# A change to a kernel

A Trainium2 kernel in raw Bass. Each change is traced through the code before it is run; then its result is given, and at the end why.

## The inputs

From the reference program:

~~~python
kernel_name = 'mk_lm_tower_d4_tok_ids1024_r4_bbac9d'
~~~

The reference program's inputs, by name, type and shape:

~~~text
x: int32 [8, 256]
L0_tok_weight: float32 [50257, 256]
L0_attn_ln1_g: float32 [256]
L0_attn_ln1_b: float32 [256]
L0_attn_ln2_g: float32 [256]
L0_attn_ln2_b: float32 [256]
L0_attn_Wr: float32 [256, 256]
L0_attn_Ww: float32 [256, 256]
L0_attn_Wk: float32 [256, 256]
L0_attn_Wv: float32 [256, 256]
L0_attn_Wo: float32 [256, 256]
L0_attn_time_decay: float32 [256]
L0_attn_time_first: float32 [256]
L0_attn_Wkey: float32 [1024, 256]
L0_attn_Wval: float32 [256, 1024]
L0_attn_Wrec: float32 [256, 256]
L0_ffn_gate_w: float32 [8, 256]
L0_ffn_w1: float32 [8, 256, 256]
L0_ffn_w2: float32 [8, 256, 256]
L0_ffn_w3: float32 [8, 256, 256]
L0_ffn_sw1: float32 [256, 256]
L0_ffn_sw2: float32 [256, 256]
L0_ffn_sw3: float32 [256, 256]
L0_ffn_expert_bias: float32 [8]
L1_attn_c_attn_w: float32 [768, 256]
L1_attn_c_attn_b: float32 [768]
L1_attn_q2l_w: float32 [32, 16]
L1_attn_q2l_b: float32 [32]
L1_attn_kv2l_w: float32 [32, 16]
L1_attn_kv2l_b: float32 [32]
L1_attn_l2o_w: float32 [16, 32]
L1_attn_l2o_b: float32 [16]
L1_attn_wqk_w: float32 [32, 32]
L1_attn_wqk_b: float32 [32]
L1_attn_cproj_w: float32 [256, 256]
L1_attn_cproj_b: float32 [256]
L1_ffn_router_w: float32 [256, 8]
L1_ffn_w_in: float32 [8, 256, 256]
L1_ffn_b_in: float32 [8, 256]
L1_ffn_w_out: float32 [8, 256, 256]
L1_ffn_b_out: float32 [8, 256]
L2_attn_Wq: float32 [256, 256]
L2_attn_bq: float32 [256]
L2_attn_Wk: float32 [256, 256]
L2_attn_bk: float32 [256]
L2_attn_Wv: float32 [256, 256]
L2_attn_bv: float32 [256]
L2_attn_Wo: float32 [256, 256]
L2_attn_bo: float32 [256]
L2_attn_idx_k: int32 [40]
L2_ffn_w_g: float32 [8, 256]
L2_ffn_c_fc: float32 [8, 256, 1024]
L2_ffn_c_proj: float32 [8, 1024, 256]
L3_attn_Wq: float32 [256, 256]
L3_attn_bq: float32 [256]
L3_attn_Wk: float32 [256, 256]
L3_attn_bk: float32 [256]
L3_attn_Wv: float32 [256, 256]
L3_attn_bv: float32 [256]
L3_attn_Wo: float32 [256, 256]
L3_attn_bo: float32 [256]
L3_attn_decay_params: float32 [16, 2]
L3_attn_mix_weights: float32 [16, 2]
L3_ffn_w_gate: float32 [1024, 256]
L3_ffn_w_up: float32 [1024, 256]
L3_ffn_w_down: float32 [256, 1024]
~~~

## The kernel

This version passes the check below. Parts that the changes do not touch are left out, as marked.

~~~python
from contextlib import ExitStack
import numpy as np
import concourse.bass as bass
from concourse import mybir
F32 = mybir.dt.float32
BF16 = mybir.dt.bfloat16
I32 = mybir.dt.int32
U32 = mybir.dt.uint32
ALU = mybir.AluOpType
# ... lines 10 to 15 stand in the diff
B = 8
S = 256
ST = S // P
T = B * S
NT = T // P
LN_EPS = 1e-5
ROUND = 1.5 * 2.0 ** 23
class Shared:
    pass
class Signals:
    def __init__(self, nc):
        self.nc, self.held = nc, []
    def __call__(self, name):
        self.held.append(self.nc.alloc_semaphore(name))
        return self.held[-1]
    def __enter__(self):
        return self
    def __exit__(self, *failed):
        if not failed[0]:
            self.nc.clear_and_free_semaphores(self.held)
            self.nc.all_engine_barrier()
        return False
def bc(ap, shape):
    return ap.unsqueeze(1).broadcast_to(shape)
def row_ap(vec, parts=P):
    return vec.partition_broadcast(parts)
def col_ap(vec):
    return vec.rearrange("(c p) -> p c", p=P)
def kxn(w):
    return w.rearrange("(c p) n -> p c n", p=P)
def normed(v, src, out, stats, mv, rstd, var_sem, rstd_sem, count):
    for t in range(ST):
        v.bn_stats(stats[:, t, :], src(t))
    v.drain()
    for t in range(ST):
        v.bn_aggr(mv[:, t, :], stats[:, t, :])
    v.drain()
    v.tensor_scalar(mv[:, :, 1:2], mv[:, :, 1:2], LN_EPS, None, ALU.add).then_inc(var_sem, 1)
    v.wait_ge(rstd_sem, count)
    for t in range(ST):
        v.tensor_scalar(out[:, t, :], src(t), mv[:, t, 0:1], rstd[:, t, 0:1], ALU.subtract, ALU.mult)
    v.drain()
def rstd_of(g, sh, mv, rstd, var_sem, rstd_sem, count):
    g.wait_ge(var_sem, count)
    g.tensor_tensor(rstd[:], mv[:, :, 1:2], sh.minus_half[:], ALU.pow).then_inc(rstd_sem, 1)
def turn(pe, out, src, ident):
    for c in range(DC):
        for t in range(ST):
            last = pe.transpose(out[:, c, t * P:(t + 1) * P], src[:, t, c * P:(c + 1) * P], ident)
    return last
def project(pe, out, w, xT, m0, m=P):
    chunks = xT.shape[1]
    for c in range(chunks):
        last = pe.matmul(out, w[:, c, m0:m0 + m], xT[:, c, :], start=(c == 0), stop=(c == chunks - 1))
    return last
def project_rows(pe, out, xT, w, t):
    chunks = xT.shape[1]
    for c in range(chunks):
        last = pe.matmul(out, xT[:, c, t * P:(t + 1) * P], w[:, c, :], start=(c == 0), stop=(c == chunks - 1))
    return last
def setup_constants(nc, ctx, sh):
    sb = lambda name, shape, dt=F32: ctx.enter_context(nc.sbuf_tensor(name, shape, dt))
    sh.h = sb("h", [P, NT, D])
    sh.ident = sb("ident", [P, P])
    sh.identb = sb("identb", [P, P], BF16)
    sh.ones = sb("ones", [P, P])
    sh.above = sb("above", [P, P])
    sh.minus_half = sb("minus_half", [P, ST, 1])
    filled = nc.alloc_semaphore("filled")
    with nc.Block() as block:
        @block.gpsimd
        def _(g):
            g.memset(sh.ident[:], 0.0)
            g.memset(sh.identb[:], 0.0)
            g.memset(sh.ones[:], 1.0)
            g.memset(sh.above[:], 1.0)
            g.memset(sh.minus_half[:], -0.5)
            g.drain().then_inc(filled, 1)
            g.wait_ge(filled, 1)
            for m in (sh.ident, sh.identb):
# ... lines 96 to 811 left out
H = 16
# ... lines 813 to 912 left out
        for h in range(H):
            v.wait_ge(self.power_ready, N * h + 1)
            v.tensor_scalar(masks[:, h, :, :], powers[0][:], ex[:, h, 0:1], None, ALU.mult
                            ).then_inc(self.power_used, 1)
            v.wait_ge(self.power_ready, N * h + 2)
            v.wait_ge(self.power_used, N * h + 1)
            v.scalar_tensor_tensor(masks[:, h, :, :], powers[1][:], ex[:, h, 1:2], masks[:, h, :, :],
                                   ALU.mult, ALU.add).then_inc(self.power_used, 1)
def attention_weights(nc, ctx, name, kind):
    sb = lambda n, shape, dt=F32: ctx.enter_context(nc.sbuf_tensor(f"{name}_{n}", shape, dt))
    wt = Shared()
    wt.Wq, wt.Wk, wt.Wv, wt.Wo = (sb(n, [P, DC, D]) for n in ("Wq", "Wk", "Wv", "Wo"))
    wt.bq, wt.bk, wt.bo = sb("bq", [P, DC]), sb("bk", [P, DC]), sb("bo", [P, D])
    if kind == "latent":
        wt.bvf = sb("bvf", [P, DC])
        wt.bd_q, wt.bd_k, wt.bd_o = (sb(n, [P, 2, P]) for n in ("bd_q", "bd_k", "bd_o"))
        wt.bd_kv, wt.bd_qk = sb("bd_kv", [P, D]), sb("bd_qk", [P, P])
        wt.rot, wt.cos, wt.sin = sb("rot", [P, P]), sb("cos", [P, S]), sb("sin", [P, S])
        wt.bl_q, wt.bl_k, wt.bl_qk, wt.bl_o = (sb(n, [P, 1]) for n in ("bl_q", "bl_k", "bl_qk", "bl_o"))
        wt.bl_v = sb("bl_v", [P, LAT])
    else:
        wt.bv, wt.parity = sb("bv", [P, D]), sb("parity", [P, 2])
    if kind == "sparse":
        wt.idx_i, wt.bvc = sb("idx_i", [P, SAMPLES], I32), sb("bvc", [P, DC])
    return wt
def clear_attention(g, wt, kind, cleared):
    if kind == "latent":
        for t in (wt.bd_q, wt.bd_k, wt.bd_kv, wt.bd_o, wt.bd_qk):
            g.memset(t[:], 0.0)
    g.drain().then_inc(cleared, 1)
def load_attention(sp, wt, kind, w, cleared, came):
    def load(dst, src, **how):
        sp.dma_start(dst, src, **how).then_inc(came, 16)
        loads.append(dst)
    loads = []
    if kind == "latent":
        for i, t in enumerate((wt.Wq, wt.Wk, wt.Wv)):
            load(t[:], kxn(w["c_attn_w"])[:, :, i * D:(i + 1) * D])
        for i, t in enumerate((wt.bq, wt.bk, wt.bvf)):
            load(t[:], col_ap(w["c_attn_b"][i * D:(i + 1) * D]), allow_slow_non_contiguous=True)
        load(wt.Wo[:], kxn(w["cproj_w"]))
        load(wt.bo[:], row_ap(w["cproj_b"]))
        for t, n in ((wt.rot, "rot"), (wt.cos, "cos"), (wt.sin, "sin")):
            load(t[:], w[n])
        col = lambda x: x.rearrange("(l a) -> l a", a=1)
        for g in range(P // LAT):
            rows = slice(g * LAT, (g + 1) * LAT)
            for t, n in ((wt.bl_q, "q2l_b"), (wt.bl_k, "kv2l_b"), (wt.bl_qk, "wqk_b")):
                load(t[rows, :], col(w[n]))
        for g in range(P // HD):
            load(wt.bl_o[g * HD:(g + 1) * HD, :], col(w["l2o_b"]))
        load(wt.bl_v[:], row_ap(w["kv2l_b"]))
        sp.wait_ge(cleared, 1)
        for g in range(P // HD):
            f = slice(g * HD, (g + 1) * HD)
            lat = slice(g % 4 * LAT, (g % 4 + 1) * LAT)
            load(wt.bd_q[f, g // 4, lat], w["q2l_w"])
            load(wt.bd_k[f, g // 4, lat], w["kv2l_w"])
            load(wt.bd_kv[f, g * LAT:(g + 1) * LAT], w["kv2l_w"])
            load(wt.bd_o[lat, g // 4, f], w["l2o_w"])
        for g in range(P // LAT):
            lat = slice(g * LAT, (g + 1) * LAT)
            load(wt.bd_qk[lat, lat], w["wqk_w"])
    else:
        for t, n in ((wt.bq, "bq"), (wt.bk, "bk")):
            load(t[:], col_ap(w[n]), allow_slow_non_contiguous=True)
        for t, n in ((wt.Wq, "Wq"), (wt.Wk, "Wk"), (wt.Wv, "Wv"), (wt.Wo, "Wo")):
            load(t[:], kxn(w[n]))
        load(wt.bo[:], row_ap(w["bo"]))
        load(wt.bv[:], row_ap(w["bv"]))
        load(wt.parity[:], w["parity"])
    if kind == "sparse":
        load(wt.idx_i[:], row_ap(w["idx_k"]))
        load(wt.bvc[:], col_ap(w["bv"]), allow_slow_non_contiguous=True)
    sp.wait_ge(came, 16 * len(loads))
def attention(nc, sh, name, kind, wt, results, shared=False, masks=None, ternary=None):
    latent, sparse, decayed = kind == "latent", kind == "sparse", kind == "decay"
    V = LAT if latent else HD
    CC = H * V // P
    KEYS = [P * (t + 1) if latent else S for t in range(ST)]
# ... lines 993 to 999 stand in the diff
        ps = lambda n, shape, dt=F32: ctx.enter_context(nc.psum_tensor(f"{name}_{n}", shape, dt))
        sem = lambda n: signals(f"{name}_{n}")
        stats, mv, rstd = sb("stats", [P, ST, 6]), sb("mv", [P, ST, 2]), sb("rstd", [P, ST, 1])
        xn = sb("xn", [P, ST, D])
        xT = sb("xT", [P, DC, S])
        Wq, Wk, Wv, Wo, bq, bk, bo = wt.Wq, wt.Wk, wt.Wv, wt.Wo, wt.bq, wt.bk, wt.bo
        gathered = [sb(f"gathered{p}", [P, K * ST, D]) for p in range(2)]
        from_shared = [sb(f"from_shared{p}", [P, ST, D]) for p in range(2)] if shared else None
        pr = [sb(f"pr{i}", [P, SW]) for i in range(2)]
        prT = [sb(f"prT{i}", [P, SW]) for i in range(2)]
        negmax = sb("negmax", [P, H, ST])
        rsum = [sb(f"rsum{p}", [P, ST, H]) for p in range(2)]
        rden = sb("rden", [P, ST, H])
        rwide = sb("rwide", [P, ST, H, V])
        ctx_raw = sb("ctx_raw", [P, CC, S])
        cT = sb("cT", [P, CC, S])
        A, Bk, Dk = (ps(n, [P, 2, 512]) for n in ("A", "B", "D"))
        C = ps("C", [P, 2, 512])
        halves = lambda bank: bank.rearrange("p (a s) -> p a s", a=2)
        chunks4 = lambda t: t[:].rearrange("p b (a s) -> p (b a) s", a=2)
        D0, D1, C1 = halves(Dk[:, 0, :]), halves(Dk[:, 1, :]), halves(C[:, 1, :])
        c_ps = chunks4(C)[:, 0:CC, :]
        z = {n: sem(n) for n in (
            "gathered0", "gathered1", "shared0", "shared1", "added", "var", "rst", "xn_ready", "turned", "xT_ready", "q_ps", "k_ps", "v_ps", "q_ready", "k_ready",
            "v_ready", "s_ps", "neg_ready", "exp_ready", "pT_ps", "pT_ready_a", "pT_ready_v", "o_ps", "rden_ready", "rwide_ready", "r_ps",
            "ctx_read", "ctx_ready", "out_ps", "out_read", "consts")}
        if ternary:
            ternary.signals(signals)
        copies = [z["pT_ready_a" if on_act else "pT_ready_v"] for on_act in ACT_COPIES]
        copied_before = [ACT_COPIES[:h].count(ACT_COPIES[h]) for h in range(H)]
        if latent:
            qf, kf, vf = (sb(n, [P, DC, S]) for n in ("qf", "kf", "vf"))
            ql, kl, qr, t1, t2 = (sb(n, [P, 4, S]) for n in ("ql", "kl", "qr", "t1", "t2"))
            kr, qq = ([sb(f"{n}{p}", [P, 4, S]) for p in range(2)] for n in ("kr", "qq"))
            vl = [sb(f"vl{p}", [P, ST, H, LAT]) for p in range(2)]
            bvf, bd_q, bd_k, bd_kv, bd_o, bd_qk = wt.bvf, wt.bd_q, wt.bd_k, wt.bd_kv, wt.bd_o, wt.bd_qk
            rot, cos, sin = wt.rot, wt.cos, wt.sin
            bl_q, bl_k, bl_qk, bl_o, bl_v = wt.bl_q, wt.bl_k, wt.bl_qk, wt.bl_o, wt.bl_v
            mask = sb("mask", [P, SW])
            yT = sb("yT", [P, DC, S])
            z.update({n: sem(n) for n in (
                "ql_ps", "kl_ps", "vl_ps", "rq_ps", "rk_ps", "qk_ps", "vf_ready", "ql_ready",
                "kl_ready", "vl_ready", "qcos_ready", "kcos_ready", "qsin_ready", "ksin_ready", "qr_ready", "kr_ready",
                "qq_ready", "y_ps", "y_ready")})
            keys, qrows = kr, [qq, qq]
        else:
            qe, qo, kT = ([sb(f"{n}{p}", [P, DC, S]) for p in range(2)] for n in ("qe", "qo", "kT"))
            ve, vo = ([sb(f"{n}{p}", [P, ST, H // 2, 2, HD]) for p in range(2)] for n in ("ve", "vo"))
            bv, parity = wt.bv, wt.parity
            bqp = sb("bqp", [P, 2, DC])
            z.update({n: sem(n) for n in ("bqp_ready", "qo_ready")})
            keys, qrows = kT, [qe, qo]
        if latent or decayed:
            sm = [sb(f"sm{i}", [P, SW]) for i in range(2)]
        if sparse:
            idx_i, idx_f, neg_i = wt.idx_i, sb("idx_f", [P, SAMPLES]), sb("neg_i", [P, SAMPLES])
            tok = sb("tok", [P, ST])
            pick = sb("pick", [P, ST, SAMPLES])
            xsT, ksT = sb("xsT", [P, DC, SAMPLES]), sb("ksT", [P, DC, SAMPLES])
            qs = sb("qs", [P, DC, S])
            bqs = sb("bqs", [P, DC])
            kd = sb("kd", [P, DC, 8, SAMPLES])
            own = sb("own", [P, 8])
            headsel = sb("headsel", [H, D])
            smax, ssum = sb("smax", [P, ST, H]), sb("ssum", [P, ST, H])
            mwork, best8 = sb("mwork", [H, S]), sb("best8", [H, 8])
            mrow = [sb(f"mrow{p}", [H, S]) for p in range(2)]
            xsum = sb("xsum", [P, DC])
            bvc = wt.bvc
            meanT = [sb(f"meanT{p}", [P, 2, DC]) for p in range(2)]
            mpart = sb("mpart", [P, DC, S])
            z.update({n: sem(n) for n in (
                "iotas", "pick_ready", "xs_ps", "xs_ready", "ks_ps", "ks_ready", "kd_ready", "ss_ps", "ss_read",
                "stand_ready", "m_ps", "m_read", "rows_ready", "kept_ps", "kept_read", "mean_ps", "mean_ready")})
        def head_rows(h):
            if latent:
                return h // 4, (h % 4) * GROUP_ROWS, 0
            return h // 8, (h % 8) // 2 * GROUP_ROWS, h % 2
        def walk(engine, first, sequence, last):
            first()
# ... lines 1080 to 1085 left out
        with nc.Block() as block:
# ... lines 1087 to 1098 left out
            def _(g):
# ... lines 1100 to 1116 left out
                if sparse:
# ... lines 1118 to 1153 left out
            def _(pe):
# ... lines 1155 to 1161 left out
                def first_scores(b, p):
                    pe.wait_ge(z["qq_ready" if latent else "q_ready"], b + 1)
                    if sparse:
# ... lines 1165 to 1167 left out
                    scores(b, p, 0)
                def turn_probs(b, h):
                    pe.wait_ge(z["exp_ready"], b * H + h + 1)
                    for t in range(ST):
                        for kb in range(KEYS[t] // P):
                            at = t * P if kb == 0 else S + (t * P if not latent else 0)
                            last = pe.transpose(Bk[:, h % 2, at:at + P], pr[h % 2][:, SCOL[t] + kb * P:SCOL[t] + (kb + 1) * P],
                                                sh.ident[:])
                    last.then_inc(z["pT_ps"], 1)
                def values(b, p, h):
                    pe.wait_ge(copies[h], b * ACT_COPIES.count(ACT_COPIES[h]) + copied_before[h] + 1)
                    c, r, odd = head_rows(h)
                    out = c_ps[r:r + GROUP_ROWS, c, :]
                    for kb in range(ST):
                        v_ = vl[p][:, kb, h, :] if latent else (ve, vo)[odd][p][:, kb, h // 2, :, :].rearrange("p a d -> p (a d)")
                        q0 = S - P if latent and kb else 0
                        last = pe.matmul(out[:, q0:S], v_, prT[h % 2][:, kb * S:kb * S + S - q0],
                                         start=(kb == 0 and (latent or not odd)),
                                         stop=(kb == ST - 1 and (latent or odd == 1)))
                    if h == H - 1:
                        last.then_inc(z["o_ps"], 1)
                def prepare(b, p, step):
                    if step == 4:
                        pe.wait_ge(z["xn_ready"], b + 1)
                        turn(pe, D0, xn, sh.ident[:]).then_inc(z["turned"], 1)
                        if sparse:
                            for c in range(DC):
                                for t in range(ST):
                                    last = pe.matmul(D1[:, c, 0:SAMPLES], xn[:, t, c * P:(c + 1) * P], pick[:, t, :],
                                                     start=(t == 0), stop=(t == ST - 1))
                            last.then_inc(z["xs_ps"], 1)
                    if step == 5:
                        pe.wait_ge(z["xT_ready"], b + 1)
                        for c in range(DC):
                            last = project(pe, (D1 if latent else C1)[:, c, :], Wq, xT, c * P)
                        last.then_inc(z["q_ps"], 1)
                    if step == (5 if latent else 6):
                        for c in range(DC):
                            last = project(pe, D0[:, c, :], Wk, xT, c * P)
                        last.then_inc(z["k_ps"], 1)
                    if latent:
                        whole = chunks4(Dk)
                        if step == 6:
                            pe.wait_ge(z["q_ready"], b + 1)
                            for c in range(DC):
                                last = project(pe, D1[:, c, :], Wv, xT, c * P)
                            last.then_inc(z["v_ps"], 1)
                        for at, src, stat, ready, done in (
                                (7, qf, bd_q, ("k_ready", "vf_ready"), "ql_ps"), (8, kf, bd_k, ("ql_ready",), "kl_ps"),
                                (10, ql, rot, ("vl_ready",), "rq_ps"), (11, kl, rot, ("qsin_ready",), "rk_ps"),
                                (12, qr, bd_qk, ("qr_ready", "ksin_ready"), "qk_ps")):
                            if step == at:
                                for n in ready:
                                    pe.wait_ge(z[n], b + 1)
                                for j in range(4):
                                    blocks = stat in (bd_q, bd_k)
                                    last = pe.matmul(whole[:, j, :], stat[:, j % 2, :] if blocks else stat[:],
                                                     src[:, j // 2 if blocks else j, :], start=True, stop=True)
                                last.then_inc(z[done], 1)
                        if step == 9:
                            pe.wait_ge(z["kl_ready"], b + 1)
                            for t in range(ST):
                                for c in range(DC):
                                    last = pe.matmul(Dk[:, t, c * D:(c + 1) * D], vf[:, c, t * P:(t + 1) * P], bd_kv[:],
                                                     start=True, stop=True)
                            last.then_inc(z["vl_ps"], 1)
                        return
                    if step == 7:
                        if sparse:
                            pe.wait_ge(z["xs_ready"], b + 1)
                        for t in range(ST):
                            last = project_rows(pe, D1[:, t, :], xT, Wv, t)
                        last.then_inc(z["v_ps"], 1)
                    if sparse and step == 8:
                        pe.wait_ge(z["q_ready"], b + 1)
                        pe.wait_ge(z["qo_ready"], b + 1)
                        for c in range(DC):
                            project(pe, C1[:, c, 0:SAMPLES], Wk, xsT, c * P)
                        for c in range(DC):
                            for k in range(DC):
# ... lines 1248 to 1255 stand in the diff
                            pe.wait_ge(z["ss_read"], b * ST + 1)
                        else:
                            pe.wait_ge(z["k_ready"], b + 1)
                        for c in range(DC):
                            out = (Dk[:, 0, :], C[:, 1, :])[c] if t == 0 else (Dk[:, 1, :], Dk[:, 0, :])[c]
# ... lines 1261 to 1267 stand in the diff
                        last.then_inc(z["m_ps"], 1)
                def tail(b, p, step):
                    if step == LATE:
                        pe.wait_ge(z["rwide_ready"], b + 1)
                        for t in range(ST):
                            for c in range(CC):
                                last = pe.transpose(chunks4(Dk)[:, c, t * P:(t + 1) * P],
                                                    rwide[:, t, :, :].rearrange("p h v -> p (h v)")[:, c * P:(c + 1) * P],
                                                    sh.ident[:])
                        last.then_inc(z["r_ps"], 1)
                    if sparse and step == LATE:
                        pe.wait_ge(z["rows_ready"], b + 1)
                        for c in range(DC):
                            last = pe.matmul(D1[:, c, :], headsel[:, c * P:(c + 1) * P], mrow[p][:], start=True, stop=True)
                        last.then_inc(z["kept_ps"], 1)
                    if latent and step == LATE + 2:
                        pe.wait_ge(z["ctx_ready"], b + 1)
                        for c in range(DC):
                            for j in range(2):
                                last = pe.matmul(D0[:, c, :], bd_o[:, j, :], cT[:, 2 * c + j, :], start=(j == 0),
                                                 stop=(j == 1))
                        last.then_inc(z["y_ps"], 1)
                    if step == LATE + 3:
                        pe.wait_ge(z["y_ready" if latent else "ctx_ready"], b + 1)
                        for t in range(ST):
                            last = project_rows(pe, (D1 if latent else C1)[:, t, :], yT if latent else cT, Wo, t)
                        last.then_inc(z["out_ps"], 1)
                def sequence(b, p, before, after):
                    for h in range(H):
                        turn_probs(b, h)
                        if h + 2 < H:
                            scores(b, p, h + 2)
                        elif after and h + 2 == H:
                            first_scores(b + 1, 1 - p)
                        elif after:
                            scores(b + 1, 1 - p, 1)
                        if h >= 1:
                            if h == 1 and before:
                                pe.wait_ge(z["ctx_read"], b)
                            values(b, p, h - 1)
                        elif before:
                            values(b - 1, 1 - p, H - 1)
                        if before:
                            tail(b - 1, 1 - p, h)
                        if after:
                            if h == 5 and before:
                                pe.wait_ge(z["out_read"], b)
                            prepare(b + 1, 1 - p, h)
                        if ternary and not before and h == 12:
                            ternary.add_partitions(pe, sh.ones[:], C1[:, 0, 0:3])
                def first():
                    if sparse:
                        pe.wait_ge(z["pick_ready"], 1)
                    for step in range(H):
                        prepare(0, 0, step)
                    first_scores(0, 0)
                    scores(0, 0, 1)
                def last():
                    values(B - 1, 1, H - 1)
                    for step in range(H):
                        tail(B - 1, 1, step)
                walk(pe, first, sequence, last)
            @block.scalar
            def _(a):
                def exps(b, p, h):
                    a.wait_ge(z["neg_ready"], b * H + h + 1)
                    for t in range(ST):
                        cols = slice(SCOL[t], SCOL[t] + KEYS[t])
                        src = sm[h % 2][:, cols] if latent or decayed else A[:, h % 2, cols]
                        a.activation(pr[h % 2][:, cols], src, ACT.Exp, bias=negmax[:, h, t:t + 1],
                                     accum_out=rsum[p][:, t, h:h + 1])
                    a.drain().then_inc(z["exp_ready"], 1)
                def copy_turned(b, h):
                    a.wait_ge(z["pT_ps"], b * H + h + 1)
                    a.copy(prT[h % 2][:], Bk[:, h % 2, 0:SW]).then_inc(z["pT_ready_a"], 1)
                def prepare(b, p, step):
                    if step == 4:
                        a.wait_ge(z["turned"], b + 1)
                        if sparse:
                            for c in range(DC):
# ... lines 1348 to 1369 left out
                    if step == 5:
                        a.wait_ge(z["q_ps"], b + 1)
                        for i, q in enumerate((qe[p],) if sparse else (qe[p], qo[p])):
# ... lines 1373 to 1375 left out
                        if sparse:
# ... lines 1377 to 1385 left out
                    if sparse and step == 8:
# ... lines 1387 to 1422 left out
            def _(v):
# ... lines 1424 to 1435 left out
                            v.tensor_reduce(negmax[:, h, t:t + 1], src[:, SCOL[t]:SCOL[t] + KEYS[t]], AXX, ALU.max, negate=True)
                        v.drain().then_inc(z["neg_ready"], 1)
                    else:
                        v.tensor_reduce(negmax[:, h, :], src.rearrange("p (t k) -> p t k", t=ST), AXX, ALU.max,
                                        negate=True).then_inc(z["neg_ready"], 1)
                def copy_turned(b, h):
                    v.wait_ge(z["pT_ps"], b * H + h + 1)
                    v.tensor_copy(prT[h % 2][:], Bk[:, h % 2, 0:SW]).then_inc(z["pT_ready_v"], 1)
                def sum_samples(b, t):
                    v.wait_ge(z["ss_ps"], b * ST + t + 1)
                    for c in range(DC):
                        bank = (Dk[:, 0, :], C[:, 1, :])[c] if t == 0 else (Dk[:, 1, :], Dk[:, 0, :])[c]
                        src = bank[:, 0:8 * SAMPLES].rearrange("p (h u) -> p h u", u=SAMPLES)
                        v.tensor_reduce(smax[:, t, 8 * c:8 * c + 8], src, AXX, ALU.max)
                        v.tensor_reduce(ssum[:, t, 8 * c:8 * c + 8], src, AXX, ALU.add)
                    v.drain().then_inc(z["ss_read"], 1)
                def combine(b, p, k):
                    rows = lambda t: sh.h[:, ds(b * ST + t, 1), :]
                    if k == 0 and shared:
                        v.wait_ge(z[f"shared{p}"], b * 8 + (16 - 8 * p))
                        v.tensor_tensor(sh.h[:, ds(b * ST, ST), :], sh.h[:, ds(b * ST, ST), :], from_shared[p][:], ALU.add)
                        v.drain()
                    if k == 0:
                        each = 16 * K * ST
                        v.wait_ge(z[f"gathered{p}"], b * (each // 2) + (each - each // 2 * p))
                    for t in range(ST):
                        v.scalar_tensor_tensor(rows(t), gathered[p][:, k * ST + t:k * ST + t + 1, :],
                                               sh.weight[:, ds(b * ST + k * NT + t, 1)], rows(t), ALU.mult, ALU.add)
                    if k == K - 1:
                        v.drain().then_inc(z["added"], 1)
                    else:
                        v.drain()
                def prepare(b, p, step):
                    if step < K:
                        combine(b, p, step)
                    if step == 2:
                        for t in range(ST):
                            v.bn_stats(stats[:, t, :], sh.h[:, ds(b * ST + t, 1), :])
                        v.drain()
                        for t in range(ST):
                            v.bn_aggr(mv[:, t, :], stats[:, t, :])
                        v.drain()
                        v.tensor_scalar(mv[:, :, 1:2], mv[:, :, 1:2], LN_EPS, None, ALU.add).then_inc(z["var"], 1)
                    if step == 3:
                        v.wait_ge(z["rst"], b + 1)
                        for t in range(ST):
                            v.tensor_scalar(xn[:, t, :], sh.h[:, ds(b * ST + t, 1), :], mv[:, t, 0:1], rstd[:, t, 0:1],
                                            ALU.subtract, ALU.mult)
                        v.drain().then_inc(z["xn_ready"], 1)
                    if step == 7:
                        v.tensor_tensor(sh.h[:, ds(b * ST, ST), :], sh.h[:, ds(b * ST, ST), :], bc(bo[:], [P, ST, D]), ALU.add)
                        v.drain()
                    if latent:
                        if step == 10:
                            v.wait_ge(z["vl_ps"], b + 1)
                            v.tensor_tensor(vl[p][:].rearrange("p t h l -> p (t h) l"),
                                            Dk[:].rearrange("p a (h l) -> p (a h) l", l=LAT),
                                            bc(bl_v[:], [P, ST * H, LAT]), ALU.add).then_inc(z["vl_ready"], 1)
                        if step == 11:
                            v.wait_ge(z["rq_ps"], b + 1)
                            v.tensor_tensor(t2[:], chunks4(Dk), bc(sin[:], [P, 4, S]), ALU.mult).then_inc(z["qsin_ready"], 1)
                        if step == 12:
                            v.wait_ge(z["rk_ps"], b + 1)
                            v.tensor_tensor(kr[p][:], chunks4(Dk), bc(sin[:], [P, 4, S]), ALU.mult).then_inc(z["ksin_ready"], 1)
                            v.drain()
                        if step == 13:
                            v.wait_ge(z["kcos_ready"], b + 1)
                            v.tensor_tensor(kr[p][:], kr[p][:], t1[:], ALU.add).then_inc(z["kr_ready"], 1)
                        return
                    if sparse and step == 6:
                        v.wait_ge(z["q_ready"], b + 1)
                        for c in range(DC):
                            last = v.tensor_scalar(qo[p][:, c, :], C1[:, c, :], parity[:, 1:2], bqp[:, 1, c:c + 1],
                                                   ALU.mult, ALU.add)
                        last.then_inc(z["qo_ready"], 1)
                    if step == 8:
                        v.wait_ge(z["v_ps"], b + 1)
                        for i, dst in enumerate((ve[p], vo[p])):
                            for t in range(ST):
                                v.tensor_tensor(dst[:, t, :, i, :], D1[:, t, :].rearrange("p (n a d) -> p n a d", a=2, d=HD)[:, :, i, :],
# ... lines 1516 to 1535 stand in the diff
                def pick_queries(p, h):
                    if h in PICK_HEADS:
                        v.max(best8[:], mwork[:])
                        v.drain()
                        v.match_replace(mwork[:], best8[:], mwork[:], NEG)
                        v.drain()
                    if h == PICK_HEADS[-1]:
                        v.tensor_scalar(mrow[p][:], mwork[:], NEG, None, ALU.is_equal)
                        v.drain().then_inc(z["rows_ready"], 1)
                def reciprocals(b, p):
                    v.wait_ge(z["exp_ready"], b * H + H)
                    v.reciprocal(rden[:], rsum[p][:]).then_inc(z["rden_ready"], 1)
                def tail(b, p, step):
                    if step == LATE + 1:
                        v.wait_ge(z["r_ps"], b + 1)
                        v.wait_ge(z["ctx_read"], b + 1)
                        v.tensor_tensor(cT[:], ctx_raw[:], chunks4(Dk)[:, 0:CC, :], ALU.mult)
                        if not sparse:
                            v.drain().then_inc(z["ctx_ready"], 1)
                    if sparse and step == LATE + 2:
                        v.wait_ge(z["kept_ps"], b + 1)
                        for c in range(DC):
                            v.tensor_scalar(mpart[:, c, :], D1[:, c, :], meanT[p][:, 1, c:c + 1], meanT[p][:, 0, c:c + 1],
                                            ALU.mult, ALU.add)
                        v.drain()
                        v.tensor_tensor(cT[:], cT[:], D1, ALU.mult)
                        v.drain()
                        v.tensor_tensor(cT[:], cT[:], mpart[:], ALU.add)
                        v.drain().then_inc(z["ctx_ready"], 1)
                    if step == LATE + 4:
                        v.wait_ge(z["out_ps"], b + 1)
                        v.tensor_tensor(sh.h[:, ds(b * ST, ST), :], sh.h[:, ds(b * ST, ST), :], D1 if latent else C1, ALU.add)
                        v.drain().then_inc(z["out_read"], 1)
                def sequence(b, p, before, after):
                    for h in range(H):
                        if h + 1 < H:
# ... lines 1572 to 1578 stand in the diff
                        if sparse:
                            pick_queries(p, h)
                        if before:
# ... lines 1582 to 1587 stand in the diff
                            if h == 13:
                                ternary.means(v, C1[:, 0, 0:3])
                        if ternary and not after and 4 <= h < 13:
                            ternary.quantise(v, h - 4)
                def first():
                    if latent:
                        v.wait_ge(z["consts"], 1)
                    else:
                        for i in range(2):
                            v.tensor_scalar(bqp[:, i, :], bq[:], parity[:, i:i + 1], None, ALU.mult)
                        for t in (*ve, *vo):
                            v.memset(t[:], 0.0)
                        if sparse:
                            v.tensor_scalar(bqs[:], bq[:], float(HD) ** -0.5, None, ALU.mult)
                        v.drain().then_inc(z["bqp_ready"], 1)
                    if sparse:
                        v.wait_ge(z["iotas"], 1)
                        v.tensor_copy(idx_f[:], idx_i[:])
                        v.drain()
                        v.tensor_scalar(neg_i[:], idx_f[:], 0.0, float(S), ALU.is_lt, ALU.mult)
                        v.drain()
                        v.tensor_tensor(idx_f[:], idx_f[:], neg_i[:], ALU.add)
                        v.drain()
                        v.tensor_scalar(idx_f[:], idx_f[:], 0.0, float(S - 1), ALU.max, ALU.min)
                        v.drain()
                        for t in range(ST):
                            v.tensor_scalar(pick[:, t, :], idx_f[:], tok[:, t:t + 1], None, ALU.is_equal)
                        v.drain().then_inc(z["pick_ready"], 1)
                    for step in range(H):
                        prepare(0, 0, step)
                    row_max(0, 0)
                def last():
                    for step in range(H):
                        tail(B - 1, 1, step)
                walk(v, first, sequence, last)
def capacity_experts(nc, sh, buf, obuf, c_fc, c_proj, masks, decay_params, mix_weights):
    F = c_fc.shape[2] // DC
    FC = F // P
    CB = CAP // P
    HALF = CAP // 2
    GB = 3
    GROUPS = 2 * FC
    with ExitStack() as ctx, Signals(nc) as signals:
        sb = lambda n, shape, dt=F32: ctx.enter_context(nc.sbuf_tensor("x2_" + n, shape, dt))
        ps = lambda n, shape, dt=F32: ctx.enter_context(nc.psum_tensor("x2_" + n, shape, dt))
        sem = lambda n: signals("x2_" + n)
        wf = [sb(f"wf{p}", [P, DC, F]) for p in range(2)]
        wp = [sb(f"wp{p}", [P, FC, D]) for p in range(2)]
        xin = [sb(f"xin{p}", [P, CB, D]) for p in range(2)]
        xT = [sb(f"xT{p}", [P, DC, CAP]) for p in range(2)]
        hT = sb("hT", [P, FC, CAP])
        r = [sb(f"r{i}", [P, HALF]) for i in range(GB)]
        y = [sb(f"y{p}", [P, CB, D]) for p in range(2)]
        p_t = [ps(f"p_t{c}", [P, 4, P]) for c in range(DC + 1)]
        p_g = [ps(f"p_g{i}", [P, 512]) for i in range(GB)]
        p_o = [ps(f"p_o{i}", [P, D]) for i in range(2)]
        x_in, wf_in, wp_in, stored = ([sem(f"{n}{p}") for p in range(2)] for n in ("x_in", "wf_in", "wp_in", "stored"))
        turned, xT_ready, g_ready, relu_ready, h_ready, o_ready, y_ready = (
            sem(n) for n in ("turned", "xT_ready", "g_ready", "relu_ready", "h_ready", "o_ready", "y_ready"))
        sent = sem("sent")
        decays = DecayMasks(nc, ctx, signals, masks, decay_params, mix_weights)
        rows = lambda m, e: m[ds(e * CAP, CAP), :].rearrange("(p t) d -> p t d", t=CB)
        with nc.Block() as block:
            @block.sync
            def _(sp):
                def load_x(e, p):
                    sp.dma_start(xin[p][:], rows(buf, e)).then_inc(x_in[p], 16)
                def load(e, p):
                    sp.dma_start(wf[p][:].rearrange("p c n -> p (c n)"), c_fc[ds(e, 1), :, :].rearrange("a p n -> (a p) n")
                                 ).then_inc(wf_in[p], 16)
                    sp.dma_start(wp[p][:].rearrange("p c n -> p (c n)"), c_proj[ds(e, 1), :, :].rearrange("a p n -> (a p) n")
                                 ).then_inc(wp_in[p], 16)
                decays.sync(sp)
                for p in range(2):
                    load(p, p)
                sp.wait_ge(sent, 16 * KT)
                for p in range(2):
                    load_x(p, p)
                with sp.Fori(1, E // 2) as k:
                    for p in range(2):
# ... lines 1668 to 1915 left out
def tower(nc, a, out):
    buf = nc.dram_tensor("slots", (SLOTS + K * T, D), F32).ap()
    obuf = nc.dram_tensor("slot_results", (SLOTS, D), F32).ap()
    with ExitStack() as ctx:
# ... lines 1920 to 1935 left out
        with ExitStack() as outer:
            w = {n: a["L2_attn_" + n] for n in ("Wq", "bq", "Wk", "bk", "Wv", "bv", "Wo", "bo", "idx_k")}
            w["parity"] = a["parity"]
            wt = attention_weights(nc, outer, "a2", "sparse")
            with ExitStack() as moe:
                sh.xn_all = xn_all(moe, 1)
                route(nc, sh, "r1", a["L1_ffn_router_w"], "softmax", (wt, "sparse", w))
                expert_tiles(nc, sh, "x1", buf, obuf, a["L1_ffn_experts"], ROUTED_TILES, False, a["L1_ffn_b_out"])
            attention(nc, sh, "a2", "sparse", wt, obuf)
# ... lines 1945 to 2006 left out
~~~

## The check

Each version is built for the chip and then run in the instruction-level simulator with its race detector on. The run must end, and the outputs must be finite and agree with the reference within bounds. A version can fail by a data race, a semaphore race, a deadlock, NaN or inf, wrong values, a read of memory that it has not written, or a refusal by the build. The simulator fills memory that was never written with NaN and refuses most reads of bytes that still belong to an earlier tile. The race detector takes semaphore waits and drains, with what follows from them, as order. Queue order serves between TensorE's matmuls and transposes, except in the row-tile case below; on another engine it does not order a compute instruction's write after an earlier compute instruction's read, whatever the distance. It also counts as data races, when nothing orders them, two engines on one PSUM bank and 32-partition quadrant, reads included; two matmuls from different row tiles of one tiling mode into one bank and quadrant; and two Pool instructions in which different Q7 cores both read or both write the same 16 partitions, the cores being counted from each operand's start partition. A wait on an engine's compute instruction covers its earlier compute instructions. Most reads of SBUF or PSUM bytes last written under another tensor's name are refused, padding included.

## Change 1, to the kernel above

~~~diff
--- before.py
+++ after.py
@@ -10,6 +10,7 @@
 ACT = mybir.ActivationFunctionType
 AXX = mybir.AxisListType.X
 ds = bass.ds
+STAGES = 8
 P = 128
 D = 256
 DC = D // P
@@ -993,7 +994,7 @@
     SCOL = [sum(KEYS[:t]) for t in range(ST)]
     SW = sum(KEYS)
     LATE = 0 if sparse else 1
-    PICK_HEADS = (5, 7, 8, 9, 10)
+    PICK_HEADS = (5, 6, 7, 8, 9)
     ACT_COPIES = [not sparse or h >= 7 for h in range(H)]
     with ExitStack() as ctx, Signals(nc) as signals:
         sb = lambda n, shape, dt=F32: ctx.enter_context(nc.sbuf_tensor(f"{name}_{n}", shape, dt))
@@ -1248,8 +1249,8 @@
                                 last = pe.matmul(C1[:, c, 64:65], Wv[:, k, c * P:(c + 1) * P], xsum[:, k:k + 1],
                                                  start=(k == 0), stop=(k == DC - 1))
                         last.then_inc(z["ks_ps"], 1)
-                    if sparse and step in (10, 11):
-                        t = step - 10
+                    if sparse and step in (11, 12):
+                        t = step - 11
                         pe.wait_ge(z["kd_ready"], b + 1)
                         pe.wait_ge(z["v_ready"], b + 1)
                         if t:
@@ -1261,7 +1262,7 @@
                             last = pe.matmul(out[:, 0:8 * SAMPLES], qs[:, c, t * P:(t + 1) * P],
                                              kd[:, c, :, :].rearrange("p h u -> p (h u)"), start=True, stop=True)
                         last.then_inc(z["ss_ps"], 1)
-                    if sparse and step == 13:
+                    if sparse and step == 14:
                         pe.wait_ge(z["stand_ready"], b + 1)
                         for t in range(ST):
                             last = pe.transpose(D1[0:H, 0, t * P:(t + 1) * P], smax[:, t, :], sh.ident[:])
@@ -1516,20 +1517,20 @@
                                                 bv[:].rearrange("p (n a d) -> p n a d", a=2, d=HD)[:, :, i, :], ALU.add)
                         v.drain().then_inc(z["v_ready"], 1)
                     if sparse:
-                        if step == 9:
+                        if step == 10:
                             v.wait_ge(z["ks_ready"], b + 1)
                             for c in range(DC):
                                 v.tensor_tensor(kd[:, c, :, :], bc(ksT[:, c, :], [P, 8, SAMPLES]),
                                                 own[:].unsqueeze(2).broadcast_to([P, 8, SAMPLES]), ALU.mult)
                             v.tensor_scalar(meanT[p][:, 1, :], meanT[p][:, 0, :], -1.0, None, ALU.mult)
                             v.drain().then_inc(z["kd_ready"], 1)
-                        if step == 11:
+                        if step == 12:
                             sum_samples(b, 0)
-                        if step == 12:
+                        if step == 13:
                             sum_samples(b, 1)
                             v.scalar_tensor_tensor(smax[:], ssum[:], -1.0 / SAMPLES, smax[:], ALU.mult, ALU.add)
                             v.drain().then_inc(z["stand_ready"], 1)
-                        if step == 14:
+                        if step == 15:
                             v.wait_ge(z["m_ps"], b + 1)
                             v.tensor_copy(mwork[:], D1[0:H, 0, :])
                             v.drain()
@@ -1572,7 +1573,7 @@
                             row_max(b, h + 1)
                         elif after:
                             row_max(b + 1, 0)
-                        if h == H - 1:
+                        if h == H - 1 and not sparse:
                             reciprocals(b, p)
                         if not ACT_COPIES[h]:
                             copy_turned(b, h)
@@ -1582,6 +1583,8 @@
                             tail(b - 1, 1 - p, h)
                         if after:
                             prepare(b + 1, 1 - p, h)
+                        if h == H - 1 and sparse:
+                            reciprocals(b, p)
                         if ternary and not before:
                             if h in (7, 9, 11):
                                 ternary.add_up(v, (h - 7) // 2)
~~~

### Trace

1. Hunks in order.
- `STAGES = 8`: a new module name; no buffer.
- `PICK_HEADS` goes from (5,7,8,9,10) to (5,6,7,8,9): moves Vector's rounds on `mwork`, `best8`, `mrow[p]`, `rows_ready`.
- TensorE sample scores move from steps 10, 11 to 11, 12, with `t = step - 11`: Dk bank 0, C bank 1, Dk bank 1, `ss_ps`.
- TensorE stand transposes move from step 13 to 14: D1 (Dk bank 1), `m_ps`.
- Vector `kd` build moves from step 9 to 10: `kd`, `meanT[p][:,1]`, `kd_ready`.
- `sum_samples` moves from 11, 12 to 12, 13: `smax`, `ssum`, `ss_read`, `stand_ready`.
- The copy of D1 into `mwork` moves from step 14 to 15.
- For sparse, `reciprocals` moves from before `copy_turned` to after `prepare` at h = 15: `rden`, `rsum[p]`, `rden_ready`.

2. `STAGES`. No printed line reads it, and it sits above `P = 128` without replacing a printed name. It has no effect on the visible code.

3. Index of `t`. Step 11 gives t = 0, step 12 gives t = 1. Vector's step 12 calls `sum_samples(b, 0)` and step 13 calls `sum_samples(b, 1)`. The bank choice is the same expression on both sides: t = 0 uses Dk bank 0 and C bank 1, t = 1 uses Dk bank 1 and Dk bank 0. They agree. `for step in range(H)` and `prepare(b + 1, 1 - p, h)` both reach 15, so the new last step does run.

4. Do the waits make a cycle in the steady state? Take sequence b, with prepare for b+1.
- Vector h=10: `row_max(b, 11)` uses scores issued by TensorE at h=9; then the `kd` build waits for `ks_ready`, fed from TensorE step 8.
- TensorE h=11: waits for `kd_ready`, `v_ready` and `k_ready`, all from earlier steps.
- Vector h=12: `row_max(b, 13)` uses scores issued at TensorE h=11 before its prepare; `sum_samples(0)` waits for `ss_ps` of TensorE step 11.
- TensorE h=12: scores(14) comes before prepare; prepare waits for `ss_read` at `b * ST + 1`, given by Vector h=12.
- Vector h=13: `row_max(14)` has its scores; `sum_samples(1)` waits for TensorE step 12.
- TensorE h=14: `first_scores(b+1)` comes first, then transposes wait for `stand_ready`, given at Vector h=13.
- Vector h=15: `row_max(b+1, 0)` takes `first_scores(b+1)`, then step 15 waits for `m_ps` of TensorE step 14, then `reciprocals` waits for `exp_ready` 16(b+1), whose row maximum for head 15 was made at Vector h=14.
Every arrow goes to an earlier point. Lines 1165-1167 inside `first_scores`, the ScalarE sequence and the Pool sequence are left out.

5. First and last trips. `first()` on TensorE runs steps 0 to 15 of batch 0, and Vector does the same, so 10 → 11 → 12 → 12 → 13 → 14 → 15 is the same chain without the row maxima. In the last sequence `after` is false: no prepare, and `reciprocals` still runs at h=15 because its new `if` stands outside `if after`. `rden_ready` is still incremented once a batch.

6. Does the D1 copy at step 15 collide with a later TensorE write into Dk bank 1? After step 14, the next writer in sequence b+1 is the tail at h=0 (`LATE` is 0): the `headsel` matmul into `D1[:, c, :]`. Its own wait, `rows_ready` at b+1, was met at Vector h=9 of sequence b, before the copy, so that wait does not cover the read. Ahead of it on TensorE stands `pe.wait_ge(z["rwide_ready"], b + 1)`. The `rwide` value for batch b needs `rden` of batch b, signalled by `rden_ready`. With the old place of `reciprocals` that increment would precede the copy and prove nothing. In the new text `if h == H - 1 and sparse: reciprocals(b, p)` follows `prepare`, whose copy is followed by `v.drain()`. So copy, drain, reciprocal increment, Pool, `rwide_ready`, matmul forms an order. The Pool line that waits on `rden_ready` is left out, but `rwide` can only come from it.

7. Sequence 0 has no tail, so who writes D1 after the batch 0 copy in `first()`? `prepare(1, 1, 4)`, behind `pe.wait_ge(z["xn_ready"], b + 1)`, given by Vector step 3 after the copy in queue order. A wait covers Vector's earlier instructions, so this is ordered.

8. Other bank reuses.
- Dk bank 0 at step 11 follows the k projection of step 6; `k_ready` guards it.
- Dk bank 1 at step 12 follows the v projection; `v_ready` guards it.
- C bank 1 at step 11 follows the ScalarE reads of the ks outputs; `ks_ready` then `kd_ready` guards it.
- Dk bank 0 at t=1 follows Vector's t=0 reads; `ss_read` guards it.
- D1 at step 14 follows Vector's t=1 reads; `stand_ready` after the drain guards it.
- Dk bank 0 at the next h=0 follows the same reads and sits behind `rwide_ready`.
- C bank 1 is next written by the tail at step 3 of the next sequence, behind `ctx_ready`, later on Vector.
`ternary` also uses C1 at h=12, but the printed "a2" call passes none.

9. Single buffers held longer.
- `kd` is rewritten a batch later behind `ks_ready`, which follows TensorE step 8, after the step 12 reads.
- `qs` is rewritten at ScalarE step 5 behind a new `q_ps`, after those reads too.
- `ksT`, read at Vector step 10, is rewritten only after `ks_ps`; TensorE step 8 waits for `qo_ready` from a later Vector instruction.
- `smax` is rewritten at step 12 behind `ss_ps`, after the stand transposes.
- `meanT[p][:,1]` is read by the tail at h=2 and next written at step 10 of the same parity, Vector against Vector with drains between.

10. Pick rounds. `mwork` of batch b+1 is written at h=15 of sequence b and used at h=5..9 of sequence b+1, five rounds as before. Each round drains after `max` and after `match_replace`. The final `tensor_scalar` into `mrow[p]` drains before the next step 15 overwrites `mwork`. `mrow[p]` was last read by the headsel matmul two batches earlier, at h=0 of the preceding sequence; Vector's `kept_ps` wait has covered it. The same five rounds give the same values.

11. Does the later `reciprocals` let `rsum[p]` or `rden` be overwritten? ScalarE writes `rsum[p]` again for batch b+2, behind `neg_ready` from `row_max(b+2, 0)`, which Vector issues at h=15 of sequence b+1, after this read. `rden` is rewritten after `r_ps` was waited for in the tail, which covers Pool's reads of it.

12. Weighing. The schedule shift is consistent on both engines, and no wait points forward. The riskiest new access is the step 15 read of D1 against the h=0 headsel matmul; the relocated `reciprocals` closes it through `rden_ready` and `rwide_ready`. The remaining doubt is the unprinted Pool and ScalarE sequences. The version is expected to pass.

Verdict before the run: it passes the check (chance of passing: 91 in 100).

### Result

The version passed the check.

## Why change 1 passed

A near version failed with a data race:

~~~text
PsumBankConflict: PSUM bank conflict (core 0): PE WRITE(a2_D) and the earlier DVE READ(a2_D) both use PSUM bank 5, partitions 0-31, and nothing orders them: the earlier instruction is DVE instruction #1356 and engine PE is only synchronized with DVE instructions through #1355.
Prior Instruction I-7125 : DVE TensorCopy wait:S[a2_m_ps]>=2 out=[dt.float32@a2_mwork_set:[[256, 16], [1, 256]]] in=[dt.float32@a2_D_set+512:[[1024, 16], [1, 256]]] 
[cut]
~~~

From that version to this one:

~~~diff
--- before.py
+++ after.py
@@ -1574,5 +1574,5 @@
                         elif after:
                             row_max(b + 1, 0)
-                        if h == H - 1:
+                        if h == H - 1 and not sparse:
                             reciprocals(b, p)
                         if not ACT_COPIES[h]:
@@ -1584,4 +1584,6 @@
                         if after:
                             prepare(b + 1, 1 - p, h)
+                        if h == H - 1 and sparse:
+                            reciprocals(b, p)
                         if ternary and not before:
                             if h in (7, 9, 11):
~~~

The weak place is the copy `v.tensor_copy(mwork[:], D1[0:H, 0, :])`, now at step 15. The next `headsel` matmul writes the same bank at h = 0 of the following sequence. Its wait on `rows_ready` was already met at h = 9, before the copy. Only `pe.wait_ge(z["rwide_ready"], b + 1)` remains, reached from `rden_ready` through the `rwide` step, whose lines are not printed.

With `if h == H - 1 and sparse: reciprocals(b, p)` after `prepare`, that signal follows the copy and its `v.drain()`. In the kernel before the change, the copy at step 14 came before the reciprocals of h = 15, so the old place was safe.

The near version kept the early call. Its message names a DVE TensorCopy from `a2_D` into `a2_mwork` with wait `a2_m_ps>=2`, hence batch 1, prepared in sequence 0. TensorE is synchronized through #1355 and the copy is #1356. #1355 is likely the reciprocal, and the PE write likely the `headsel` matmul, since the message does not name it. The deciding rule is the stated check's: two engines on one bank and quadrant need an order, reads included. The PSUM page calls such overlap a hardware error on trn2; a chip was not run.

The trace in hindsight. The forecast was right. Step 6 decided it: it found that `rows_ready` does not cover the copy, and that the moved `reciprocals` orders the matmul after the drain. It also said the old place would "prove nothing", which the near version's message bears out. Step 6 rests on the unprinted Pool wait on `rden_ready`, as it says; parts of steps 8 and 9 rest on unprinted ScalarE lines, and step 4 leaves lines out too. The pass settles those doubts for the simulator: no deadlock and no unordered bank access was reported. It settles nothing about a chip.

To carry over. When a PSUM read moves later in a software-pipelined loop, find the next TensorE write to that bank and check that the signal it waits on is still issued after the read; a signal that used to follow the read may now precede it.
